# A change to a kernel

A Trainium2 kernel in Tile for eight cores. Each change is traced through the code before it is run; then its result is given, and at the end why.

## The inputs

From the reference program:

~~~python
kernel_name = 'mk_cond_resid_d1_seqx_r2_e96b3f'
_drawn_inputs = setup_float32
def setup_float32(seed: int=0):
    np.random.seed(seed)
    _w = jnp.asarray
    def _rec_inputs():
        import jax
        import jax.numpy as jnp
        _rk = jax.random.key(0)
        x = -0.0003929 + 0.9999 * jax.random.normal(jax.random.fold_in(_rk, 1), (128, 128, 512), jnp.float32)
        _lenS = 128 - jax.random.randint(jax.random.fold_in(_rk, 7), (128,), 0, max(1, 128 // 4) + 1, jnp.int32)
        _lenS2 = 128 - jax.random.randint(jax.random.fold_in(_rk, 8), (128,), 0, max(1, 128 // 4) + 1, jnp.int32)
        cond_2048 = 0.00782532 + 1.00527 * jax.random.normal(jax.random.fold_in(_rk, 11), (128, 1024), jnp.float32)
        return (x, cond_2048)
    x, cond_2048 = _rec_inputs()
    def _L0_cond_setup():
        import jax, jax.numpy as jnp
        import numpy as np
        B, S, D_MODEL, D_INNER, D_STATE = (4, 2048, 512, 1024, 16)
        key = jax.random.key(0)
        ks = jax.random.split(key, 12)
        inp = {'x': jax.random.normal(ks[0], (B, S, D_MODEL), jnp.float32), 't_emb': jax.random.normal(ks[1], (B, D_INNER), jnp.float32), 'W_in': jax.random.normal(ks[2], (2 * D_INNER, D_MODEL), jnp.float32) * 0.02, 'W_conv': jax.random.normal(ks[3], (D_INNER, 1, 4), jnp.float32) * 0.1, 'b_conv': jnp.zeros((D_INNER,), jnp.float32), 'ln_g': jnp.ones((D_INNER,), jnp.float32), 'ln_b': jnp.zeros((D_INNER,), jnp.float32), 'W_xproj': jax.random.normal(ks[4], (3 * D_STATE, D_INNER), jnp.float32) * 0.02, 'W_dt': jax.random.normal(ks[5], (D_STATE, D_STATE), jnp.float32) * 0.01, 'b_dt': jax.random.uniform(ks[6], (D_STATE,), jnp.float32) * 0.1, 'A_log': jax.random.normal(ks[7], (D_STATE,), jnp.float32) * 0.1, 'D': jnp.ones((D_INNER,), jnp.float32) * 0.1, 'W_out': jax.random.normal(ks[8], (D_MODEL, D_INNER), jnp.float32) * 0.02}
        return inp
    _L0_cond_all = _L0_cond_setup()
    _L0_cond_in = {k: v for k, v in _L0_cond_all.items() if k in ('W_in', 'W_conv', 'b_conv', 'ln_g', 'ln_b', 'W_xproj', 'W_dt', 'b_dt', 'A_log', 'D', 'W_out')}
    del _L0_cond_all
    return {'x': x, 'cond_2048': cond_2048, 'L0_cond_W_in': _L0_cond_in['W_in'], 'L0_cond_W_conv': _L0_cond_in['W_conv'], 'L0_cond_b_conv': _L0_cond_in['b_conv'], 'L0_cond_ln_g': _L0_cond_in['ln_g'], 'L0_cond_ln_b': _L0_cond_in['ln_b'], 'L0_cond_W_xproj': _L0_cond_in['W_xproj'], 'L0_cond_W_dt': _L0_cond_in['W_dt'], 'L0_cond_b_dt': _L0_cond_in['b_dt'], 'L0_cond_A_log': _L0_cond_in['A_log'], 'L0_cond_D': _L0_cond_in['D'], 'L0_cond_W_out': _L0_cond_in['W_out']}
def setup_float32(seed=0):
    import zlib
    import numpy as np
    out = dict(_drawn_inputs(seed))
    spreads = {'L0_cond_b_conv': (0.0, 0.1),
     'L0_cond_ln_g': (1.0, 0.2),
     'L0_cond_ln_b': (0.0, 0.1),
     'L0_cond_D': (0.10000000149011612, 0.6)}
    factors = {'L0_cond_W_dt': 34.564, 'L0_cond_b_dt': 27.367, 'L0_cond_A_log': 8.0}
    for name, (base, spread) in spreads.items():
        noise = np.random.default_rng([zlib.crc32(name.encode()), seed]).standard_normal(out[name].shape)
        drawn = base * np.exp(spread * noise) if base else spread * noise
        out[name] = jnp.asarray(drawn.astype(out[name].dtype))
    for name, factor in factors.items():
        out[name] = (out[name] * factor).astype(out[name].dtype)
    return out
def setup_inputs():
    return {k: jnp.asarray(v).astype(jnp.bfloat16) for k, v in setup_float32(0).items()}
~~~

## The kernel

This version passes the check below.

~~~python
from contextlib import ExitStack
import ml_dtypes
import numpy as np
import concourse.bass as bass
from concourse import mybir
from concourse.dve_ops import TENSOR_ADD_SAT
F32 = mybir.dt.float32
F16 = mybir.dt.float16
BF16 = mybir.dt.bfloat16
ACT = mybir.ActivationFunctionType
ALU = mybir.AluOpType
NB = 16
S = 128
DM = 512
DI = 1024
TB = 16
NK = S // TB
PREFIX = "L0_cond_"
def input_shard_spec():
    eight = ("core_a", "core_b", "hbm")
    return {"x": (eight, None, None), "cond_2048": (eight, None)}
def _constants():
    p = np.arange(128)
    j, tq, b = p // 32, (p // 8) % 4, p % 8
    t = tq * 4 + j
    dp = np.zeros((128, 4, 128), np.float16)
    for s in range(4):
        dp[(p + 32 * s) % 128, s, p] = 1
    pi = np.zeros((128, 128), np.float32)
    pi[p, t * 8 + b] = 1
    m48 = np.zeros((128, 48), np.float32)
    m48[:32, :32] = np.eye(32)
    rep = np.zeros((128, 128), np.float32)
    rep[p[:16], :] = (np.arange(128)[None, :] % 16 == np.arange(16)[:, None])
    first = [("idb", np.eye(128)), ("piT", pi.T)]
    half = [
        ("dp", dp.reshape(128, 512)),
        ("mtok", b[:, None] == np.arange(8)),
        ("rt", t[:, None] == np.arange(16)),
        ("mbd", (p // 16)[:, None] == np.arange(8)),
        ("mt4", tq[:, None] == np.arange(4)),
        ("m32", (p % 32)[:, None] == np.arange(32)),
    ]
    brain = [
        ("pi", pi),
        ("m48", m48),
        ("rep", rep),
    ]
    return first, half, brain
def kernel(tc, ins, outs):
    nc = tc.nc
    ctx = ExitStack()
    with ctx:
        _body(ctx, tc, nc, ins, outs)
def _body(ctx, tc, nc, ins, outs):
    x, cond = ins["x"], ins["cond_2048"]
    W = {k[len(PREFIX):]: v for k, v in ins.items() if k.startswith(PREFIX)}
    out = outs[0]
    cst = ctx.enter_context(tc.sbuf_pool(name="cst", bufs=1))
    wrk = ctx.enter_context(tc.sbuf_pool(name="wrk", bufs=2))
    hp = ctx.enter_context(tc.sbuf_pool(name="hp", bufs=16))
    pu = ctx.enter_context(tc.psum_pool(name="pu", bufs=3))
    pb = ctx.enter_context(tc.psum_pool(name="pb", bufs=2))
    C = {}
    parts3 = _constants()
    def load_const(i, nm, dt, npdt, eng):
        arr = np.concatenate([np.asarray(v, np.float32) for _, v in parts3[i]], axis=1).astype(npdt)
        t_ = cst.tile(list(arr.shape), dt, name="k_" + nm)
        eng.dma_start(out=t_[:], in_=nc.inline_tensor(arr, name="c_" + nm)[:])
        o = 0
        for n, v in parts3[i]:
            C[n] = t_[:, o:o + v.shape[1]]
            o += v.shape[1]
    early = [True]
    flip = [0]
    def bank(dtype=F32):
        n = 512 if dtype == F32 else 1024
        if early[0]:
            flip[0] += 1
            if flip[0] % 5 > 1:
                return pu.tile([128, 2 * n], dtype, name="u", tag="u")[:, 0:n]
        return pb.tile([128, n], dtype, name="bank", tag="bank")[:, :]
    WT = []
    def fetch_win(r):
        wt = hp.tile([128, 2, DM], BF16, name="wt", tag="h0", bufs=16)
        nc.sync.dma_start(out=wt[:], in_=W["W_in"][r * 128:(r + 2) * 128, :].rearrange("(a p) d -> p a d", p=128))
        WT.append((r, wt))
    ones = hp.tile([128, 128], F16, name="ones", tag="h1", bufs=16)
    nc.vector.memset(ones[:], 1.0)
    gb = cst.tile([128, DI], BF16, name="gb")
    nc.vector.memset(gb[:], 0.0)
    half = cst.tile([128, 2], F32, name="half")
    nc.vector.memset(half[:], 0.5)
    warm = cst.tile([128, 2], F32, name="warm")
    load_const(0, "ci", BF16, ml_dtypes.bfloat16, nc.sync)
    idb = C["idb"]
    wcr = hp.tile([8, 512], BF16, name="wcr", tag="h1", bufs=16)
    nc.scalar.dma_start(out=wcr[:], in_=W["W_conv"][:, :, :].rearrange("(o p) a q -> o (p a q)", p=128))
    load_const(1, "ch", F16, np.float16, nc.gpsimd)
    dp = C["dp"].rearrange("p (s n) -> p s n", s=4)
    fetch_win(0)
    xs = [wrk.tile([128, 2, DM], BF16, name="x", tag="x", bufs=5)]
    xq = x[:, :, :].rearrange("(g b) t d -> b t g d", g=2)
    for b, eng in enumerate((nc.scalar, nc.gpsimd, nc.sync, nc.scalar, nc.gpsimd, nc.sync, nc.scalar, nc.gpsimd)):
        eng.dma_start(out=xs[0][b::8, :, :], in_=xq[b, 0:TB])
    fetch_win(2)
    cnd = hp.tile([16, DI], BF16, name="cnd", tag="h1", bufs=16)
    nc.gpsimd.dma_start(out=cnd[:], in_=cond[:, :])
    vrow = hp.tile([24, 128], BF16, name="vrow", tag="h1", bufs=16)
    for i, n in enumerate(("ln_g", "ln_b", "b_conv")):
        nc.scalar.dma_start(out=vrow[8 * i:8 * i + 8, :], in_=W[n][:].rearrange("(o p) -> o p", p=128))
    nc.scalar.activation(warm[:], half[:], ACT.Silu)
    fetch_win(4)
    fetch_win(6)
    load_const(2, "cb", BF16, ml_dtypes.bfloat16, nc.sync)
    wx = hp.tile([48, DI], BF16, name="wx", tag="h1", bufs=16)
    nc.sync.dma_start(out=wx[:], in_=W["W_xproj"][:, :])
    nc.sync.dma_start(out=C["m48"][32:48, 32:48], in_=W["W_dt"][:, :].rearrange("a b -> b a"), allow_slow_non_contiguous=True)
    small = cst.tile([16, 2], BF16, name="small")
    nc.sync.dma_start(out=small[:, 0:1], in_=W["b_dt"][:].unsqueeze(1), allow_slow_non_contiguous=True)
    nc.sync.dma_start(out=small[:, 1:2], in_=W["A_log"][:].unsqueeze(1), allow_slow_non_contiguous=True)
    nc.gpsimd.dma_start(out=gb[16:17, :], in_=W["ln_g"][:].unsqueeze(0))
    nc.gpsimd.dma_start(out=gb[17:18, :], in_=W["ln_b"][:].unsqueeze(0))
    winT = cst.tile([128, 4, 2 * DI], BF16, name="winT")
    woutT = cst.tile([128, 8, DM], BF16, name="woutT")
    dbc = cst.tile([128, DI], BF16, name="dbc")
    nc.gpsimd.dma_start(out=dbc[:], in_=W["D"][:].partition_broadcast(128))
    xdr = [nc.dram_tensor(f"xrel{k}", [2, 128, DM], BF16) for k in range(NK)]
    def relay_x(k):
        if k < NK:
            for g in range(2):
                nc.sync.dma_start(out=xdr[k][g].rearrange("(t b) d -> b t d", b=8), in_=x[g * 8:g * 8 + 8, k * TB:(k + 1) * TB, :])
    def load_x(k):
        t_ = wrk.tile([128, 2, DM], BF16, name="x", tag="x", bufs=5)
        nc.sync.dma_start(out=t_[:], in_=xdr[k][:, :, :].rearrange("g p d -> p g d"))
        xs.append(t_)
    relay_x(1)
    wp = cst.tile([128, 8, 49], F16, name="wp")
    nc.vector.memset(wp[:], 1.0)
    zero16 = cst.tile([128, 16], F32, name="zero16")
    nc.vector.memset(zero16[:], 0.0)
    minus1 = cst.tile([128, 2, 16], F32, name="minus1")
    nc.vector.memset(minus1[:], -1.0)
    xr = cst.tile([128, 8, 2, 19, 8], F16, name="xr")
    nc.gpsimd.memset(xr[:, :, :, 0:3, :].rearrange("p c g t b -> p (c g) (t b)"), 0.0)
    NW = 2
    WYs, MSs = [], []
    for i in range(NW):
        ms = cst.tile([128, 2, 128], F16, name=f"ms{i}")
        nc.gpsimd.memset(ms[:], 0.0)
        MSs.append(ms)
        wy = cst.tile([128, 2, 16, 32], F16, name=f"wy{i}")
        nc.gpsimd.memset(wy[:], 0.0)
        WYs.append(wy)
    hzero = hp.tile([128, DI], F16, name="h", tag="h1", bufs=16)
    nc.gpsimd.memset(hzero[:], 0.0)
    cvec = cst.tile([128, 56], F32, name="cvec")
    lng, lnb, bcv = cvec[:, 0:8], cvec[:, 8:16], cvec[:, 16:24]
    teT = cst.tile([128, 8, 2, 8], F32, name="teT")
    diagw = cst.tile([128, 8, 4, 128], F16, name="diagw")
    dg = cst.tile([128, 8, 128], F16, name="dg")
    mt4 = cst.tile([128, 4], F32, name="mt4")
    wraw = cst.tile([128, 8, 48], F16, name="wraw")
    srow = cst.tile([128, 2, 48], F32, name="srow")
    bda = cst.tile([128, 2], F32, name="bda")
    bB = hp.tile([128, 8, 128], F16, name="bB", tag="h1", bufs=16)
    def turn_win():
        r, wt = WT.pop(0)
        pt = bank(BF16)
        for a in range(2):
            for kd in range(4):
                nc.tensor.transpose(pt[:, (kd * 2 + a) * 128:(kd * 2 + a + 1) * 128], wt[:, a, kd * 128:(kd + 1) * 128], idb)
        if early[0] and r % 4:
            nc.vector.tensor_copy(out=winT[:, :, r * 128:(r + 2) * 128], in_=pt.rearrange("p (k c) -> p k c", k=4))
        else:
            nc.scalar.copy(out=winT[:, :, r * 128:(r + 2) * 128], in_=pt.rearrange("p (k c) -> p k c", k=4))
    def warm_up():
        ps = bank()
        for _ in range(9):
            nc.tensor.matmul(ps, lhsT=ones[:], rhs=ones[:].unsqueeze(1).to_broadcast([128, 4, 128]), start=True, stop=True)
    def taps():
        pt = bank(BF16)
        for q in range(4):
            nc.tensor.transpose(pt[:, 8 * q:8 * q + 8], wcr[:].rearrange("o (p q) -> o q p", q=4)[:, q, :], idb[0:8, 0:8])
        nc.vector.tensor_copy(out=cvec[:, 24:56], in_=pt[:, 0:32])
    def diagonals(c):
        for q in range(4):
            nc.vector.tensor_scalar(out=diagw[:, c, q, :], in0=dp[:, 0, :], scalar1=cvec[:, 24 + q * 8 + c:25 + q * 8 + c], scalar2=None, op0=ALU.mult)
    def embedding():
        pt = bank(BF16)
        for c in range(8):
            nc.tensor.transpose(pt[:, 16 * c:16 * c + 16], cnd[:, c * 128:(c + 1) * 128], idb[0:16, 0:16])
        nc.vector.tensor_copy(out=teT[:].rearrange("p c g b -> p (c g b)"), in_=pt[:, 0:128])
    def vectors():
        pt = bank(BF16)
        nc.tensor.transpose(pt[:, 0:24], vrow[:], idb[0:24, 0:24])
        nc.vector.tensor_copy(out=cvec[:, 0:24], in_=pt[:, 0:24])
        nc.vector.tensor_copy(out=mt4[:], in_=C["mt4"])
        nc.gpsimd.tensor_copy(out=bB[:], in_=lnb.unsqueeze(2).to_broadcast([128, 8, 128]))
        for c in range(8):
            nc.gpsimd.tensor_tensor(out=dg[:, c, :], in0=dp[:, 0, :], in1=lng[:, c:c + 1].to_broadcast([128, 128]), op=ALU.mult)
    def project_weights():
        wps = bank()
        for c in range(8):
            nc.tensor.matmul(wps[:, c * 48:(c + 1) * 48], lhsT=wx[:, c * 128:(c + 1) * 128], rhs=C["m48"][0:48, :], start=True, stop=True)
        nc.vector.tensor_copy(out=wraw[:], in_=wps[:, 0:384].rearrange("p (c m) -> p c m", c=8))
        nc.vector.tensor_tensor(out=wp[:, :, 0:48], in0=wraw[:], in1=lng.unsqueeze(2).to_broadcast([128, 8, 48]), op=ALU.mult)
    def more_weights():
        srp = bank()
        for c in range(8):
            nc.tensor.matmul(srp[:, 0:48], lhsT=ones[:], rhs=wp[:, c, 0:48], start=(c == 0), stop=(c == 7))
        for c in range(8):
            nc.tensor.matmul(srp[:, 64:112], lhsT=bB[:, c, :], rhs=wraw[:, c, :], start=(c == 0), stop=(c == 7))
        nc.vector.tensor_copy(out=srow[:], in_=srp[:, 0:128].rearrange("p (a m) -> p a m", a=2)[:, :, 0:48])
        bap = bank()
        nc.tensor.matmul(bap[:, 0:2], lhsT=C["rep"][0:16, :], rhs=small[:], start=True, stop=True)
        nc.vector.tensor_copy(out=bda[:, 0:1], in_=bap[:, 0:1])
        nc.scalar.activation(bda[:, 1:2], bap[:, 1:2], ACT.Tanh)
        nc.vector.tensor_scalar(out=bda[:, 1:2], in0=bda[:, 1:2], scalar1=-0.01, scalar2=None, op0=ALU.mult)
    def piece(pe, act=0.0, pool=0.0, need=None, mark=None):
        return pe, act, pool, need, mark
    def late_weights():
        for r in range(8, 16, 2):
            fetch_win(r)
        wts = []
        for r in range(4):
            wt = hp.tile([128, DI], BF16, name="wt", tag="h0", bufs=16)
            nc.sync.dma_start(out=wt[:], in_=W["W_out"][r * 128:(r + 1) * 128, :])
            wts.append(wt)
        for _ in range(4):
            yield piece(0.55, 0.95)
            turn_win()
        for r in range(4):
            yield piece(0.55, 0.95)
            pt = bank(BF16)
            for c in range(8):
                nc.tensor.transpose(pt[:, c * 128:(c + 1) * 128], wts[r][:, c * 128:(c + 1) * 128], idb)
            nc.scalar.copy(out=woutT[:, :, r * 128:(r + 1) * 128], in_=pt.rearrange("p (c m) -> p c m", c=8))
    ST = {}
    def front(k):
        st = ST[k] = {}
        yield piece(0.55, 0.95, need=("x", k), mark=("xT", k))
        if k == 0:
            warm_up()
            turn_win()
            taps()
        pt = bank(BF16)
        for kd in range(4):
            for g in range(2):
                nc.tensor.transpose(pt[:, (kd * 2 + g) * 128:(kd * 2 + g + 1) * 128], xs[k][:, g, kd * 128:(kd + 1) * 128], C["piT"])
        xT = st["xT"] = wrk.tile([128, 4, 2, 128], BF16, name="xT", tag="xT", bufs=4)
        if k == 0:
            nc.vector.tensor_copy(out=xT[:].rearrange("p a b c -> p (a b c)"), in_=pt)
        else:
            nc.scalar.copy(out=xT[:].rearrange("p a b c -> p (a b c)"), in_=pt)
        if k == 0:
            diagonals(0)
            diagonals(1)
            embedding()
        xc = st["xc"] = wrk.tile([128, 8, 2, 224], F16, name="xc", tag="xc", bufs=2)
        def conv(cp):
            ps = bank()
            for a in range(2):
                c = cp * 2 + a
                for g in range(2):
                    for q in range(4):
                        nc.tensor.matmul(ps[:, a * 256 + g * 128:a * 256 + (g + 1) * 128], lhsT=diagw[:, c, q, :],
                                         rhs=xr[:, c, g, q:q + 16, :].rearrange("p (u j) b -> p j u b", j=4), start=(q == 0), stop=(q == 3))
            for a in range(2):
                c = cp * 2 + a
                nc.scalar.activation(xc[:, c, :, 96:224], ps[:, a * 256:(a + 1) * 256].rearrange("p (g n) -> p g n", g=2), ACT.Silu, bias=bcv[:, c:c + 1])
            if k == 0:
                for a in range(2):
                    c = cp * 2 + a
                    nc.gpsimd.tensor_copy(out=xc[:, c, :, 0:96], in_=xc[:, c, :, 128:224])
            elif cp == 3:
                nc.scalar.dma_start(out=xc[:, :, :, 0:96].rearrange("p c g n -> p (c g) n"), in_=xc[:, :, :, 128:224].rearrange("p c g n -> p (c g) n"))
        for cp in range(4):
            if k == 0:
                if cp < 3:
                    turn_win()
                if cp == 1:
                    vectors()
            yield piece(-0.58, need=("xT", k))
            ps = bank()
            for a in range(2):
                c = cp * 2 + a
                o = ps[:, a * 256:(a + 1) * 256]
                for kd in range(4):
                    for g in range(2):
                        nc.tensor.matmul(o[:, g * 128:(g + 1) * 128], lhsT=winT[:, kd, c * 128:(c + 1) * 128], rhs=xT[:, kd, g, :].rearrange("p (j u b) -> p u j b", u=4, j=4), start=(kd == 0 and g == 0 and a == 0), stop=(kd == 3), skip_group_check=True)
                if a == 0:
                    yield piece(0.58, 0.5, 1.1, mark=("xr", k, cp))
            dst = xr[:, cp * 2:cp * 2 + 2, :, 3:19, :].rearrange("p c g t b -> p (c g) t b")
            src = ps.rearrange("p (e t b) -> p e t b", e=4, t=16)
            emb = teT[:, cp * 2:cp * 2 + 2].rearrange("p c g b -> p (c g) b").unsqueeze(2).to_broadcast([128, 4, 16, 8])
            if early[0]:
                nc.vector.tensor_tensor(out=dst, in0=src, in1=emb, op=ALU.add)
                if k == 0 and cp < 3:
                    diagonals(2 * cp + 2)
                    diagonals(2 * cp + 3)
            else:
                nc.scalar.copy(out=dst, in_=src)
                nc.gpsimd.tensor_tensor(out=dst, in0=dst, in1=emb, op=ALU.add)
            if cp:
                yield piece(1.1, 0.75, need=("xr", k, cp - 1))
                conv(cp - 1)
        yield piece(1.1, 0.75, need=("xr", k, 3), mark=("xc", k))
        if k == 0:
            project_weights()
            more_weights()
        conv(3)
        yield piece(1.4, 0.2, 0.45, need=("xc", k), mark=("pr", k))
        ps = bank()
        psv = ps.rearrange("p (g n) -> p g n", g=2)
        for g in range(2):
            for c in range(8):
                for j in range(4):
                    blk = xc[:, c, g, 96 + 32 * j:128 + 32 * j]
                    nc.tensor.matmul(psv[32 * j:32 * j + 32, g, 0:32], lhsT=blk, rhs=blk, start=(c == 0 and g == 0), stop=(c == 7), skip_group_check=True)
            for c in range(8):
                nc.tensor.matmul(psv[:, g, 32:81], lhsT=xc[:, c, g, 96:224], rhs=wp[:, c, :], start=False, stop=(c == 7), skip_group_check=True)
        pr = st["pr"] = wrk.tile([128, 2, 81], F32, name="pr", tag="pr", bufs=1)
        nc.scalar.copy(out=pr[:], in_=psv[:, :, 0:81])
        if k + 1 < NK:
            nc.gpsimd.tensor_copy(out=xr[:, :, :, 0:3, :].rearrange("p c g t b -> p (c g) (t b)"),
                                  in_=xr[:, :, :, 16:19, :].rearrange("p c g t b -> p (c g) (t b)"))
    def back(k):
        st = ST[k]
        xc, pr = st["xc"], st["pr"]
        yield piece(0, 0, 0.3, need=("pr", k), mark=("a0", k))
        fast = early[0]
        ve = nc.vector if fast else nc.gpsimd
        e2 = wrk.tile([128, 2], F32, name="e2", tag="e2")
        junk = wrk.tile([128, 2, 32], F32, name="jd", tag="jd", bufs=1)
        if fast:
            for g in range(2):
                nc.vector.tensor_tensor_reduce(out=junk[:, g, :], in0=pr[:, g, 0:32], in1=C["m32"], scale=1.0 / DI, scalar=0.0, op0=ALU.mult, op1=ALU.add, accum_out=e2[:, g:g + 1])
        else:
            nc.gpsimd.tensor_tensor(out=junk[:], in0=pr[:, :, 0:32], in1=C["m32"].unsqueeze(1).to_broadcast([128, 2, 32]), op=ALU.mult)
        yield piece(0, 0.45, 2.2, need=("a0", k), mark=("b0", k))
        if not fast:
            for g in range(2):
                nc.scalar.activation(junk[:, g, :], junk[:, g, :], ACT.Copy, scale=1.0 / DI, accum_out=e2[:, g:g + 1])
        sv = wrk.tile([128, 4, 2], F32, name="sv", tag="sv")
        ms = MSs[k % NW]
        ve.tensor_scalar(out=sv[:, 0, :], in0=pr[:, :, 80], scalar1=-1.0 / DI, scalar2=1.0, op0=ALU.mult, op1=ALU.mult)
        ve.tensor_tensor(out=sv[:, 3, :], in0=sv[:, 0, :], in1=sv[:, 0, :], op=ALU.mult)
        ve.tensor_tensor(out=sv[:, 3, :], in0=e2[:], in1=sv[:, 3, :], op=ALU.subtract)
        ve.tensor_scalar(out=sv[:, 3, :], in0=sv[:, 3, :], scalar1=0.0, scalar2=1e-5, op0=ALU.max, op1=ALU.add)
        nc.gpsimd.tensor_tensor(out=sv[:, 1, :], in0=sv[:, 3, :], in1=half[:], op=ALU.pow)
        wide = [128, 2, 48]
        q = wrk.tile(wide, F32, name="q", tag="q")
        q2 = wrk.tile(wide, F32, name="q2", tag="q2")
        ve.tensor_tensor(out=q[:], in0=srow[:, 0, :].unsqueeze(1).to_broadcast(wide), in1=sv[:, 0, :].unsqueeze(2).to_broadcast(wide), op=ALU.mult)
        ve.tensor_tensor(out=q[:], in0=q[:], in1=pr[:, :, 32:80], op=ALU.add)
        yield piece(0, 0, 1.8, need=("b0", k), mark=("b1", k))
        if fast:
            nc.vector.reciprocal(out=sv[:, 2, :], in_=sv[:, 1, :])
        else:
            nc.gpsimd.tensor_tensor(out=sv[:, 2, :], in0=sv[:, 1, :], in1=minus1[:, 0, 0:2], op=ALU.pow)
        ve.tensor_copy(out=ms[:, :, 16:19], in_=sv[:, 0:3, :].rearrange("p a g -> p g a"))
        ve.tensor_tensor(out=q2[:], in0=srow[:, 1, :].unsqueeze(1).to_broadcast(wide), in1=sv[:, 1, :].unsqueeze(2).to_broadcast(wide), op=ALU.mult)
        ve.tensor_tensor(out=q[:], in0=q[:], in1=q2[:], op=ALU.add)
        ve.tensor_tensor(out=q[:], in0=q[:], in1=sv[:, 2, :].unsqueeze(2).to_broadcast(wide), op=ALU.mult)
        yield piece(0.5, 0.6, need=("b1", k), mark=("b2", k))
        pm = bank()
        for gh in range(4):
            nc.tensor.matmul(pm[:, gh * 128:(gh + 1) * 128], lhsT=ms[:, gh // 2, :], rhs=dp[:, (4 - gh) % 4, :], start=True, stop=True)
        msT = wrk.tile([128, 512], F16, name="msT", tag="msT", bufs=1)
        nc.scalar.copy(out=msT[:], in_=pm)
        pr2 = bank()
        for gh in range(4):
            nc.tensor.matmul(pr2[:, gh:gh + 1], lhsT=dp[:, (4 - gh) % 4, :], rhs=ms[:, gh // 2, 18:19], start=True, stop=True)
        rs = wrk.tile([128, 4], F32, name="rs", tag="rs")
        nc.scalar.copy(out=rs[:], in_=pr2[:, 0:4])
        yield piece(1.1, 1.15, need=("b2", k))
        xn = st["xn"] = [wrk.tile([128, 2, 512], F16, name=f"xn{g}", tag=f"xn{g}", bufs=2) for g in range(2)]
        n2 = wrk.tile([128, 4], F32, name="n2", tag="n2")
        for gh in range(4):
            g, h = gh // 2, gh % 2
            ps = bank()
            for c4 in range(4):
                c = h * 4 + c4
                nc.tensor.matmul(ps[:, c4 * 128:(c4 + 1) * 128], lhsT=xc[:, c, g, (3 - gh) * 32:(3 - gh) * 32 + 128], rhs=dg[:, c, :], start=(c4 == 0), stop=False, skip_group_check=True)
            nc.tensor.matmul(ps, lhsT=msT[:, gh * 128:(gh + 1) * 128], rhs=gb[:, h * 512:(h + 1) * 512], start=False, stop=True, skip_group_check=True)
            nc.scalar.activation(xn[g][:, h, :], ps, ACT.Copy, scale=rs[:, gh:gh + 1])
            if gh == 1:
                yield piece(1.1, 2.45, need=("b2", k))
        for gh in range(4):
            g, h = gh // 2, gh % 2
            jk = wrk.tile([128, 512], BF16, name="jk", tag="jk", bufs=1)
            if fast and h:
                nc.vector.tensor_tensor_reduce(out=jk[:], in0=xn[g][:, h, :], in1=xn[g][:, h, :], scale=1.0, scalar=0.0, op0=ALU.mult, op1=ALU.add, accum_out=n2[:, gh:gh + 1])
            else:
                nc.scalar.activation(jk[:], xn[g][:, h, :], ACT.Square, accum_out=n2[:, gh:gh + 1])
            if gh == 1:
                yield piece(0, 1.4, mark=("b5", k))
        n2b = wrk.tile([128, 4], BF16, name="n2b", tag="n2b")
        nc.scalar.copy(out=n2b[:], in_=n2[:])
        yield piece(0.15, 0.1, 0.75, need=("b5", k), mark=("b6", k))
        pn = bank()
        for gh in range(4):
            nc.tensor.matmul(pn[:, gh // 2:gh // 2 + 1], lhsT=dp[:, gh, :], rhs=n2b[:, gh:gh + 1], start=(gh % 2 == 0), stop=(gh % 2 == 1))
        sB = wrk.tile([128, 2], F32, name="sB", tag="sB")
        nc.scalar.copy(out=sB[:], in_=pn[:, 0:2])
        nc.gpsimd.tensor_tensor(out=sB[:], in0=sB[:], in1=half[:], op=ALU.pow)
        yield piece(0, 0, 2.1, need=("b6", k), mark=("b7", k))
        ve.tensor_scalar(out=sB[:], in0=sB[:], scalar1=1.0, scalar2=1.0, op0=ALU.min, op1=ALU.mult)
        ve.tensor_tensor(out=q[:, :, 0:16], in0=q[:, :, 0:16], in1=sB[:].unsqueeze(2).to_broadcast([128, 2, 16]), op=ALU.mult)
        L = wrk.tile([128, 2, 3, 128], F16, name="L", tag="L", bufs=1)
        for g in range(2):
            ve.tensor_tensor(out=L[:, g, :, :].rearrange("p s (b d) -> p s b d", b=8),
                                    in0=q[:, g, :].rearrange("p (s d) -> p s d", s=3).unsqueeze(2).to_broadcast([128, 3, 8, 16]),
                                    in1=C["mtok"].unsqueeze(1).unsqueeze(3).to_broadcast([128, 3, 8, 16]), op=ALU.mult)
        yield piece(0.2, 0.6, need=("b7", k), mark=("b8", k))
        sc = bank()
        scp = sc[:, 0:96].rearrange("p (g s t) -> p g s t", g=2, s=3)
        for g in range(2):
            for s_ in range(3):
                nc.tensor.matmul(scp[:, g, s_, :], lhsT=L[:, g, s_, :], rhs=C["rt"], start=True, stop=True)
        av = wrk.tile([128, 2, 16], F32, name="av", tag="av")
        nc.scalar.activation(av[:], scp[:, :, 2, :], ACT.Tanh, bias=bda[:, 0:1])
        scv = wrk.tile([128, 2, 2, 16], F32, name="scv", tag="scv")
        nc.scalar.copy(out=scv[:], in_=scp[:, :, 0:2, :])
        nc.scalar.activation(av[:], av[:], ACT.Copy, scale=bda[:, 1:2], bias=1.0)
        yield piece(0, 0, 2.6, need=("b8", k), mark=("b9", k))
        P = st["P"] = wrk.tile([128, 2, 16], F32, name="P", tag="P")
        for g in range(2):
            init = 1.0 if k == 0 else ST[k - 1]["P"][:, g, 15:16]
            nc.vector.tensor_tensor_scan(out=P[:, g, :], data0=av[:, g, :], data1=zero16[:], initial=init, op0=ALU.mult, op1=ALU.add)
        rP = wrk.tile([128, 2, 16], F32, name="rP", tag="rP")
        nc.vector.reciprocal(out=rP[:], in_=P[:])
        BT = wrk.tile([128, 2, 16], F32, name="BT", tag="BT")
        ve.tensor_tensor(out=BT[:], in0=scv[:, :, 0, :], in1=rP[:], op=ALU.mult)
        Lt = wrk.tile([128, 2, 224], F16, name="Lt", tag="Lt", bufs=1)
        for g in range(2):
            for lo, n, j0 in ((96, 4, 0), (0, 3, 1)):
                ve.tensor_tensor(out=Lt[:, g, lo:lo + 32 * n].rearrange("p (j u b) -> p j u b", j=n, u=4),
                                        in0=BT[:, g, :].rearrange("p (u j) -> p j u", j=4)[:, j0:j0 + n, :].unsqueeze(3).to_broadcast([128, n, 4, 8]),
                                        in1=C["mbd"].unsqueeze(1).unsqueeze(1).to_broadcast([128, n, 4, 8]), op=ALU.mult)
        yield piece(0.5, 1.9, 1.8, need=("b9", k))
        pw = bank()
        for gh in range(4):
            nc.tensor.matmul(pw[:, gh * 128:(gh + 1) * 128], lhsT=Lt[:, gh // 2, (3 - gh) * 32:(3 - gh) * 32 + 128], rhs=dp[:, 0, :], start=True, stop=True)
        WU = st["WU"] = wrk.tile([128, 4, 4, 128], F16, name="WU", tag="WU")
        for u in range(4):
            nc.scalar.activation(WU[:, :, u, :], pw.rearrange("p (a n) -> p a n", a=4), ACT.Copy, scale=mt4[:, u:u + 1])
        st["wy"] = True
        hl = st["hl"] = wrk.tile([128, 2, 2, 16], F32, name="hl", tag="hl")
        ve.tensor_scalar(out=hl[:, 0], in0=rP[:], scalar1=10.0, scalar2=1.0, op0=ALU.mult, op1=ALU.mult)
        ve.tensor_scalar(out=hl[:, 1], in0=rP[:], scalar1=-10.0, scalar2=1.0, op0=ALU.mult, op1=ALU.mult)
        CP = wrk.tile([128, 2, 16], F32, name="CP", tag="CP")
        nc.gpsimd.tensor_tensor(out=CP[:], in0=scv[:, :, 1, :], in1=P[:], op=ALU.mult)
        WY = st["WY"] = WYs[k % NW]
        for g in range(2):
            for u in range(4):
                nc.gpsimd.tensor_tensor(out=WY[:, g, u * 4:u * 4 + 4, u * 8:u * 8 + 8],
                                        in0=CP[:, g, u * 4:u * 4 + 4].unsqueeze(2).to_broadcast([128, 4, 8]),
                                        in1=C["mbd"].unsqueeze(1).to_broadcast([128, 4, 8]), op=ALU.mult)
    def inject(k, t, g):
        st = ST[k]
        u_ = pu.tile([128, DI], F32, name="u", tag="u")
        for h in range(2):
            gh = g * 2 + h
            r = 32 * ((t + gh) % 4)
            nc.tensor.matmul(u_[:, h * 512:(h + 1) * 512], lhsT=st["WU"][r:r + 32, gh, t // 4, :], rhs=st["xn"][g][r:r + 32, h, :], start=True, stop=True)
        return u_
    def burst(k, t):
        return [inject(k, t, g) for g in range(2)]
    def scan(k, t, g, u_):
        st = ST[k]
        hs = st.setdefault("h", {})
        prev = hzero if (k == 0 and t == 0) else (hs[t - 1, g] if t else ST[k - 1]["h"][TB - 1, g])
        hn = hs[t, g] = hp.tile([128, DI], F16, name=f"h{g}", tag=f"h{g}", bufs=16)
        nc.vector.custom_op(TENSOR_ADD_SAT, out=hn[:], in0=prev[:], in1=u_[:], s0=st["hl"][:, 0, g, t:t + 1], s1=st["hl"][:, 1, g, t:t + 1])
    def scan_step(k, t, us):
        for g in range(2):
            scan(k, t, g, us[g])
    def make_xd(k, g, h):
        xd = ST[k].setdefault("xd", {})
        if h == 0:
            xd[g] = wrk.tile([128, 2, 512], F16, name=f"xd{g}", tag=f"xd{g}", bufs=1)
        nc.gpsimd.tensor_tensor(out=xd[g][:, h, :], in0=ST[k]["xn"][g][:, h, :], in1=dbc[:, h * 512:(h + 1) * 512], op=ALU.mult)
    evs = [nc.dram_tensor(f"ev{i}", [8, 128, 2 * DM], BF16) for i in range(NK - 1)]
    ov = out[:, :, :].rearrange("(r g b) (k t) d -> k r g t b d", r=8, g=2, k=NK)
    ovb = out[:, :, :].rearrange("(r g b) (k t) d -> k g b t r d", r=8, g=2, k=NK)
    def y_rows(ps, k, g, h, us, first, fresh=False):
        st = ST[k]
        if first:
            nc.tensor.matmul(ps, lhsT=dp[:, g * 2 + h, :], rhs=st["xd"][g][:, h, :], start=True, stop=False, skip_group_check=True)
        for u in us:
            for j in range(4):
                t = u * 4 + j
                nc.tensor.matmul(ps[32 * j:32 * j + 32, :], lhsT=st["WY"][:, g, t, :], rhs=st["h"][t, g][:, h * 512:(h + 1) * 512], start=(fresh and u == us[0]), stop=(u == us[-1]), skip_group_check=True)
    def first_y(k):
        st = ST[k]
        st["ya"] = []
        for g in range(2):
            for h in range(2):
                yield piece(1.0, 0.5, need=("xd", k, g))
                ps = bank()
                y_rows(ps, k, g, h, (0, 1), True)
                ya = wrk.tile([128, 512], F16, name="ya", tag="ya", bufs=5)
                nc.scalar.copy(out=ya[:], in_=ps)
                st["ya"].append(ya)
    def second_y(k):
        st = ST[k]
        st["yb"] = []
        for g in range(2):
            for h in range(2):
                yield piece(0.72, 0.5, 1.1, mark=("second", k, g, h))
                ps = bank()
                y_rows(ps, k, g, h, (2, 3), False, True)
                y2 = wrk.tile([128, 512], F16, name="y2", tag="y2", bufs=4)
                nc.scalar.copy(out=y2[:], in_=ps)
                ya = st["ya"][g * 2 + h]
                nc.gpsimd.tensor_tensor(out=ya[:], in0=ya[:], in1=y2[:], op=ALU.add)
    def gates(k, mult):
        st = ST[k]
        st["sg"] = []
        for g in range(2):
            sg = wrk.tile([128, 2, 512], BF16, name="sg", tag="sg")
            st["sg"].append(sg)
            for h in range(2):
                yield piece(1.0, 0.5, 1.1 if mult else 0, need=("xT", k), mark=("yb", k, g))
                ps = bank()
                for kd in range(4):
                    nc.tensor.matmul(ps, lhsT=st["xT"][:, kd, g, :], rhs=winT[:, kd, DI + h * 512:DI + (h + 1) * 512], start=(kd == 0), stop=(kd == 3))
                nc.scalar.activation(sg[:, h, :], ps, ACT.Silu)
                if mult:
                    yb = wrk.tile([128, 512], BF16, name="yb", tag="yb", bufs=5)
                    nc.gpsimd.tensor_tensor(out=yb[:], in0=st["ya"][g * 2 + h][:], in1=sg[:, h, :], op=ALU.mult)
                    st["yb"].append(yb)
    def turn_z(k, g):
        st = ST[k]
        pt = bank(BF16)
        for c in range(8):
            nc.tensor.transpose(pt[:, c * 128:(c + 1) * 128], st["yb"][g * 2 + c // 4][:, (c % 4) * 128:(c % 4 + 1) * 128], C["pi"])
        zT = wrk.tile([128, 8, 128], BF16, name="zT", tag="zT")
        st.setdefault("zT", {})[g] = zT
        return pt, zT[:].rearrange("p a b -> p (a b)")
    def project(k, g, ps, cs, residual):
        if residual:
            nc.tensor.matmul(ps, lhsT=idb, rhs=xs[k][:, g, :], start=True, stop=False)
        for c in cs:
            nc.tensor.matmul(ps, lhsT=ST[k]["zT"][g][:, c, :], rhs=woutT[:, c, :], start=(c == 0 and not residual), stop=(c == 7))
    def phase3(k):
        st = ST[k]
        yield from gates(k, True)
        for g in range(2):
            yield piece(0.55, 0.95, need=("yb", k, g), mark=("zT", k, g))
            pt, zf = turn_z(k, g)
            nc.scalar.copy(out=zf, in_=pt)
        st["ot"] = wrk.tile([128, 2, DM], BF16, name="ot", tag="ot")
        for g in range(2):
            yield piece(-1.08, need=("zT", k, g))
            ps = bank()
            project(k, g, ps, range(4), False)
            yield piece(1.08, 0.5, 1.1, mark=("ot", k))
            project(k, g, ps, range(4, 8), False)
            of = wrk.tile([128, DM], F32, name="of", tag="of", bufs=1)
            nc.scalar.copy(out=of[:], in_=ps)
            nc.gpsimd.tensor_tensor(out=st["ot"][:, g, :], in0=of[:], in1=xs[k][:, g, :], op=ALU.add)
    def gather(k):
        yield piece(0, need=("ot", k))
        ot, ev = ST[k]["ot"], evs[k]
        with tc.collective(replica_groups=[list(range(8))], shared_outs=[ev[:, :, :]], sems=1) as cc:
            (recv,) = cc.sems
            cc.remote_dma_broadcast_einops(ev[:, :, :], ot[:].rearrange("p g d -> p (g d)"), remote_sem=recv, repeat="R p f -> S R p f", strict_dest=False)
            cc.wait_inc(recv, 16, acquire=[ev[:, :, :]])
        for r in range(8):
            for g in range(2):
                nc.sync.dma_start(out=ov[k, r, g], in_=ev[r, :, g * DM:(g + 1) * DM].rearrange("(t b) d -> t b d", b=8))
    every = winT[:].rearrange("p a b -> p (a b)").rearrange("p (g r d) -> p g r d", g=2, r=8)
    def drain(*gens):
        gens = list(gens)
        while gens:
            for g_ in list(gens):
                if next(g_, None) is None:
                    gens.remove(g_)
    def chain(*gens):
        for g_ in gens:
            yield from g_
    class Clock:
        def __init__(self):
            self.pe = self.act = self.pool = 0.0
            self.ends = [0.0, 0.0, 0.0]
            self.banks = [0.0, 0.0]
            self.is_open = False
            self.marks = {}
        def start(self, piece, need=True):
            begin = self.pe
            if need and piece[3]:
                begin = max(begin, self.marks.get(piece[3], 0.0))
            return begin if self.is_open or not piece[0] else max(begin, self.banks[0])
        def run(self, piece):
            pe, act, pool, _, mark = piece
            begin = end = self.start(piece)
            if pe:
                self.pe = end = begin + abs(pe)
                self.is_open = pe < 0
            if act:
                self.act = end = max(self.act, end + 0.15) + act
            if pe > 0:
                self.banks = [self.banks[1], end + 0.15]
            if pool:
                self.pool = end = max(self.pool, end + 0.15) + pool
            if mark:
                self.marks[mark] = end + 0.15
        def inject(self, back, cost):
            self.pe = max(self.pe, self.ends[-back] + 0.1) + cost
            return self.pe
        def scan(self, ready, extra=0.0):
            self.ends = self.ends[1:] + [max(self.ends[-1], ready + 0.15) + 1.26 + extra]
    class Streams:
        def __init__(self, clock):
            self.clock = clock
            self.gens, self.open, self.spent = [], None, 0.0
        def add(self, gen, cost, head=0.0, side=False):
            first = next(gen, None)
            if first:
                self.gens.append([gen, head, (1.0 - head) / cost, side, first])
        def __bool__(self):
            return bool(self.gens)
        def step(self, deadline=None, side=True, only_side=False, only=None):
            gens = [self.open] if self.open else [e for e in self.gens if (e[3] if only_side else side or not e[3])]
            if only in gens:
                gens = [only]
            if not gens:
                return None
            def order(e_):
                wait = self.clock.start(e_[4]) - self.clock.start(e_[4], False) - 0.1
                if e_[4][2] and not e_[3]:
                    wait = max(wait, self.clock.pool - self.clock.pe - 2.0)
                return max(wait, 0.0), not e_[3], e_[1]
            e = min(gens, key=order)
            now = e[4]
            if deadline is not None and self.clock.start(now) + abs(now[0]) > deadline:
                return None
            self.clock.run(now)
            if not e[3]:
                self.spent += abs(now[0])
            e[1] += abs(now[0]) * e[2]
            self.open = e if now[0] < 0 else None
            e[4] = next(e[0], None)
            if e[4] is None:
                self.gens.remove(e)
            return "side" if e[3] and now[0] else True
    E = mybir.EngineType
    with tc.manual_schedule(engines={E.PE, E.DVE, E.Pool, E.Activation}):
        drain(front(0))
        load_x(1)
        relay_x(2)
        chain_ = back(0)
        next(chain_)
        f1 = front(1)
        next(f1)
        fill = {1: 1, 3: 1, 5: 1, 7: 1, 8: 1, 9: 1, 10: 1}
        n = 0
        while True:
            more = next(chain_, None)
            for _ in range(fill.get(n, 0)):
                next_f1 = next(f1, None)
            if more is None:
                break
            n += 1
        early[0] = False
        clock = Clock()
        def resumed(first, gen):
            yield first
            yield from gen
        us = burst(0, 0)
        ready = [clock.inject(1, 0.2), clock.inject(1, 0.2)]
        for k in range(NK - 1):
            streams = Streams(clock)
            if k == 0:
                load_x(2)
                relay_x(3)
                clock.marks["x", 2] = 4.0
            if k == 0:
                streams.add(chain(resumed(next_f1, f1), front(2)), 18.0)
                streams.add(late_weights(), 5.0)
                total = 18.0 + 5.0
            else:
                streams.add(chain(second_y(k - 1), phase3(k - 1), gather(k - 1)), 13.5)
                main = streams.gens[0]
                total = 14.5
                if k + 2 < NK:
                    streams.add(front(k + 2), 12.0)
                    total += 12.0
            total += 4.0
            side = None
            for t in range(TB):
                scan_step(k, t, us)
                for r in ready:
                    clock.scan(r)
                if t == TB // 2 and k + 3 < NK:
                    load_x(k + 3)
                    relay_x(k + 4)
                    clock.marks["x", k + 3] = clock.pe + 4.0
                if t == TB // 2:
                    streams.add(first_y(k), 4.0, 0.4)
                if side is None and ("pr", k + 1) in clock.marks:
                    side = back(k + 1)
                    streams.add(side, 4.0, 0.0, True)
                limit = 2
                while streams.spent < (t + 1) * total / TB + 2.0:
                    did = streams.step(clock.ends[-1] - 0.55, limit > 0)
                    if did is None:
                        break
                    limit -= did == "side"
                if t == 7 and k:
                    while ("second", k - 1, 1, 1) not in clock.marks:
                        assert streams.step(only=main)
                if t in (3, 4, 6, 7):
                    g, h = divmod((3, 4, 6, 7).index(t), 2)
                    make_xd(k, g, h)
                    clock.pool = max(clock.pool, clock.ends[-2]) + 1.1
                    clock.marks["xd", k, g] = clock.pool + 0.15
                if t == TB - 1:
                    while "wy" not in ST[k + 1]:
                        if side is None and ("pr", k + 1) in clock.marks:
                            side = back(k + 1)
                            streams.add(side, 4.0, 0.0, True)
                        did = streams.step(only_side=side is not None)
                        assert did
                us = burst(k + (t + 1) // TB, (t + 1) % TB)
                ready = [clock.inject(3, 0.2), clock.inject(2, 0.2)]
            while streams.step():
                pass
        k = NK - 1
        st = ST[k]
        st["yb"], st["ot"] = {}, wrk.tile([128, 2, DM], BF16, name="ot", tag="ot")
        half_t = TB // 2
        seq = [(t, g) for t in range(half_t) for g in range(2)] + [(t, g) for g in range(2) for t in range(half_t, TB)]
        queue = {seq[0]: us[0], seq[1]: us[1]}
        streams = Streams(clock)
        streams.add(chain(second_y(k - 1), phase3(k - 1), gather(k - 1)), 13.5)
        streams.add(gates(k, False), 4.0, 0.5)
        ys = {}
        cc_stack = ExitStack()
        def multiply(g, h):
            yb = wrk.tile([128, 512], BF16, name="yb", tag="yb", bufs=5)
            nc.vector.tensor_tensor(out=yb[:], in0=ys[g, h], in1=st["sg"][g][:, h, :], op=ALU.mult)
            st["yb"][g * 2 + h] = yb
        def finish_z(g):
            pt, zf = turn_z(k, g)
            nc.scalar.copy(out=zf[:, 0:512], in_=pt[:, 0:512])
            if g:
                nc.vector.tensor_copy(out=zf[:, 512:1024], in_=pt[:, 512:1024])
            else:
                nc.scalar.copy(out=zf[:, 512:1024], in_=pt[:, 512:1024])
        def finish_o(g):
            ps = bank()
            project(k, g, ps, range(8), True)
            nc.scalar.copy(out=st["ot"][:, g, :], in_=ps)
            cc.remote_dma_broadcast_einops(every[:, g], st["ot"][:, g, :], remote_sem=cc.sems[g], repeat="R p f -> S p R f")
        def store(g):
            cc.wait_inc(cc.sems[g], 16, acquire=[every[:, g]])
            for b in range(8):
                (nc.scalar if g and b % 2 else nc.sync).dma_start(out=ovb[k, g, b], in_=every[b::8, g])
        for i, (t, g) in enumerate(seq):
            scan(k, t, g, queue.pop((t, g)))
            clock.scan(ready.pop(0))
            if i + 2 < len(seq):
                queue[seq[i + 2]] = inject(k, *seq[i + 2])
                ready.append(clock.inject(2, 0.3))
            while streams.spent < (i + 1) * 17.5 / 20 + 1.0 and streams.step(clock.ends[-1] + 2.0 - 0.1):
                pass
            if i in (6, 9, 12, 15):
                j = (6, 9, 12, 15).index(i)
                make_xd(k, j // 2, j % 2)
            if i == 22:
                while streams.step():
                    pass
                cc = cc_stack.enter_context(tc.collective(replica_groups=[list(range(8))], shared_outs=[every], sems=2))
            if i in (23, 24):
                h = i - 23
                ys[0, h] = bank()
                y_rows(ys[0, h], k, 0, h, range(4), True)
            if i in (24, 25):
                multiply(0, i - 24)
            if i == 26:
                finish_z(0)
            if i == 28:
                finish_o(0)
            if i == 29:
                acc = pu.tile([128, DI], F32, name="u", tag="u")
                for h in range(2):
                    ys[1, h] = acc[:, h * 512:(h + 1) * 512]
                    y_rows(ys[1, h], k, 1, h, range(3), True)
        for h in range(2):
            y_rows(ys[1, h], k, 1, h, (3,), False)
        for h in range(2):
            multiply(1, h)
        finish_z(1)
        finish_o(1)
        store(0)
        store(1)
        cc_stack.close()
~~~

## The check

Each version is built for the chip and then run in the instruction-level simulator with its race detector on. The run must end, and the outputs must be finite and agree with the reference within bounds. A version can fail by a data race, a semaphore race, a deadlock, NaN or inf, wrong values, a read of memory that it has not written, or a refusal by the build. The simulator fills memory that was never written with NaN and refuses most reads of bytes that still belong to an earlier tile. Tile gives a tile its slot at its first write; tiles of one tag take their slots in the order in which the code first writes them, while other ready work may be reordered; a deadlock over slots is found when the kernel is built.

## Change 1, to the kernel above

~~~diff
--- before.py
+++ after.py
@@ -523,7 +523,7 @@
             sg = wrk.tile([128, 2, 512], BF16, name="sg", tag="sg")
             st["sg"].append(sg)
             for h in range(2):
-                yield piece(1.0, 0.5, 1.1 if mult else 0, need=("xT", k), mark=("yb", k, g))
+                yield piece(1.0, 0.5, 1.1 if mult else 0, need=("xT", k), mark=("yb", k, g, h))
                 ps = bank()
                 for kd in range(4):
                     nc.tensor.matmul(ps, lhsT=st["xT"][:, kd, g, :], rhs=winT[:, kd, DI + h * 512:DI + (h + 1) * 512], start=(kd == 0), stop=(kd == 3))
@@ -549,7 +549,7 @@
         st = ST[k]
         yield from gates(k, True)
         for g in range(2):
-            yield piece(0.55, 0.95, need=("yb", k, g), mark=("zT", k, g))
+            yield piece(0.55, 0.95, need=("yb", k, g, 1), mark=("zT", k, g))
             pt, zf = turn_z(k, g)
             nc.scalar.copy(out=zf, in_=pt)
         st["ot"] = wrk.tile([128, 2, DM], BF16, name="ot", tag="ot")
@@ -699,7 +699,11 @@
                     load_x(k + 3)
                     relay_x(k + 4)
                     clock.marks["x", k + 3] = clock.pe + 4.0
-                if t == TB // 2:
+                if t in (5, 6, 8, 9) and k:
+                    g, h = divmod((5, 6, 8, 9).index(t), 2)
+                    while ("yb", k - 1, g, h) not in clock.marks:
+                        assert streams.step(only=main)
+                if t == (9 if k else 8):
                     streams.add(first_y(k), 4.0, 0.4)
                 if side is None and ("pr", k + 1) in clock.marks:
                     side = back(k + 1)
@@ -710,8 +714,9 @@
                     if did is None:
                         break
                     limit -= did == "side"
-                if t == 7 and k:
-                    while ("second", k - 1, 1, 1) not in clock.marks:
+                if t in (2, 3, 5, 6) and k:
+                    g, h = divmod((2, 3, 5, 6).index(t), 2)
+                    while ("second", k - 1, g, h) not in clock.marks:
                         assert streams.step(only=main)
                 if t in (3, 4, 6, 7):
                     g, h = divmod((3, 4, 6, 7).index(t), 2)
~~~

### Trace

1. The diff, hunk by hunk.
 - `gates`: the mark becomes `("yb", k, g, h)`. A Clock key only.
 - `phase3`: `need=("yb", k, g, 1)`. A Clock key only.
 - Main loop: for k ≥ 1, forced steps of `main` at t = 5, 6, 8, 9 until a gate piece is marked; `first_y(k)` joins at t = 9 (t = 8 for k = 0). Touches tags ya, yb, sg, bank, xd.
 - Main loop: the forced `second_y(k - 1)` pieces move from t = 7 to t = 2, 3, 5, 6. Touches ya, y2, bank, WY, h.

2. Do the marks fit together? `Clock.run` stores a mark in `step`, and `e[4] = next(e[0], None)` then runs the body after that yield, so a mark seen by a `while` means that the body has been emitted. The old key `("yb", k, g)` was used in `phase3` only, and that line changes with it. The last section's `gates(k, False)` writes `("yb", 7, g, h)`, which nobody needs. A key that is missing costs 0.0 through `marks.get`. The keys agree.

3. Can a forced loop fail its assert or spin? `main = streams.gens[0]` is set for k ≥ 1, and both loops test k. `main` yields four second pieces in order (0,0), (0,1), (1,0), (1,1), then four gates in the same order. At t = 2 only (0,0) is demanded; at t = 5 gate (0,0) is demanded before second (1,0) is tested, so once that loop ends all four second pieces and one gate have been emitted. Where `front(k + 2)` is open after `piece(-0.58)`, `gens = [self.open]`, `only in gens` is false, and the open piece is finished first. No deadline is passed, so `step` returns True or "side". Each loop ends with its mark, before `main` is exhausted.

4. Does emission now read anything not yet written? Take k = 1, t = 2: `second_y(0)` reads `st["h"][8..15, g]`, `ST[0]["WY"]` and `st["ya"]`. All 16 scans of k = 0 were emitted, and `while streams.step(): pass` emptied `first_y(0)`, which filled `ya`. `st["yb"]` is made at the start of `second_y`. Gate (0,0) at t = 5 reads `st["xT"]` from `front(0)` and `st["ya"][0]` after its add on Pool. k = 4 and k = 6 look the same, since each iteration drains. Every name has a writer.

5. Could ya, with 5 slots, lock up? `first_y(k)` writes four tiles; its second needs the slot of `ya(k - 1)[0]`, whose last reader is the multiply of gate (0,0). At t = 9 the order in the text is: loop until `("yb", k - 1, 1, 1)`, then `streams.add(first_y(k), ...)`. All four multiplies thus precede the first new ya in program order on Pool, and ACT's copy waits only on earlier work. k = 0 has no earlier ya and keeps t = 8. This is closed by the placement of that `while` ahead of the `add`.

6. The other tags under the new order.
 - y2 (4): each is read at once by a Pool add.
 - yb (5) and sg (2): the readers of `k - 2` were drained an iteration before.
 - xd (1): `make_xd(k)` at t = 3, 4, 6, 7 overwrites xd(k-1), read by `first_y(k - 1)`, drained. `first_y(k)` at t = 9 follows all four writes.
 - h (16 each): `scan(k, 8, g)` takes the slot of h(k-1)[8], read last by `second_y(k - 1)`, now emitted by the end of t = 6. `first_y(k)` reads h(k)[0..7], replaced only in iteration k+1, after the drain.
 - bank (2): in the main loop's streams for k ≥ 1, filled and evacuated within one piece, or across an open pair that `self.open` keeps together.
 No tile's first write waits on later code here.

7. WY is a fixed buffer, not a rotating tag: `WYs[k % NW]` with NW = 2, so the last piece of `back(k + 1)` overwrites what `second_y(k - 1)` reads. If emitted first, values would be wrong without any race. The Clock times that piece: a0 0.6, b0 3.7, b1 5.8, b2 7.2, two scaled copies to about 12.1, b5 13.6, b6 15.1, b7 17.5, b8 18.6, b9 21.5. Against 2.52 per t with the deadline `clock.ends[-1] - 0.55`, it comes near t = 8. Second (1,1) is now forced by t = 6, earlier than before. The forced loop takes `main` only, so it cannot pull the side stream forward, and the margin grows.

8. pr has one slot: could `front(k + 2)` write pr before `back(k + 1)` has emitted its read in b0? b0 starts near 0.6 of iteration k, while the front has roughly 10 units of PE work ahead of its pr piece. Forced `main` pieces raise `clock.pe` and delay the front further. pr(k+2) stays behind the read.

9. The last section has no edit, but inherits Clock state. sg has 2 slots, shared there by `gates(6, True)` and `gates(7, False)`. If all of sg7 were written before sg6 finished, ACT would wait on a multiply emitted much later: a deadlock. `order` prefers gates(7) when `clock.pool - clock.pe - 2.0` is positive for a piece with Pool work. With Pool not ahead at the start, two second pieces leave pool − pe at 3.72 − 1.44 = 2.28, so one gates(7) piece goes in. That is (0,0), writing sg7 g0 in one slot; PE advances by about 1.1 and the difference falls to about 1.2. Later pieces come about one per scan, PE moves 1.3 against Pool's 1.1, and the wait stays near 0, so progress decides: `main` reaches about 0.44 before its last gate, below 0.5. sg6 g0 and g1 use the second slot in turn, then sg7 g1.

10. Does the change push Pool ahead at that entry? In iteration 6 the streams hold 12.3 of `main` and 4.0 of `first_y`, with total 18.5 and no front. The target is reached near t = 12, and the forced steps bring `main`'s Pool work forward. What may be left for the drain is mostly `first_y(6)`, which has no Pool cost. back(7) ends its Pool work before t = 15. The entry is no worse, though this estimate by hand is not a full replay of the Clock.

11. PE, ACT and Pool neighbours: `manual_schedule` keeps their program order, and every moved instruction depends on earlier ones only. The Trainium skill's PSUM page makes an access to one bank × quadrant by two engines at once an error; the forced pieces get their banks from `bank()` as tiles, whose evacuation is tracked, so no raw sharing appears. Operands, shapes and start flags are unaltered. No SBUF or PSUM space is added.

12. `gather(k - 1)` may move in time. Its ev is one DRAM tensor per k, ot has two tiles, and every core runs the same order. `load_x(k + 3)` at t = 8 takes the x slot of x(k-2), whose reader `phase3(k - 2)` was drained in iteration k-1. Neither order affects the other.

13. Weighing: the riskiest new access is the second ya of `first_y(k)` over `ya(k - 1)[0]`, closed by `while ("yb", k - 1, g, h) not in clock.marks` ahead of the `add` at t = 9. The one residue is the Clock-dependent sg order in the last section, estimated safe. The forecast is a pass.

Verdict before the run: it passes the check (chance of passing: 86 in 100).

### Result

The version passed the check.

## Why change 1 passed

A near version deadlocked:

~~~text
concourse.bass_interp.DeadlockException: Deadlock detected!
Tile x_2768 (needed by I-2769, InstDMACopy from kernel.py::135) is waiting for a slot of tag 'x' (without tag= or offset=, a tile's tag is its name) of pool 'wrk' (bufs=5); all of that tag's slots are held by x_124, x_1258, x_2019, x_588, x_808.
Tile ya_2180 (needed by I-2181, InstTensorCopy from kernel.py::505) is waiting for a slot of tag 'ya' (without tag= or offset=, a tile's tag is its name) of pool 'wrk' (bufs=5); all of that tag's slots are held by ya_1437, ya_1524, ya_2033, ya_2114, ya_2168.
[cut]
~~~

From that version to this one:

~~~diff
--- before.py
+++ after.py
@@ -524,5 +524,5 @@
             st["sg"].append(sg)
             for h in range(2):
-                yield piece(1.0, 0.5, 1.1 if mult else 0, need=("xT", k), mark=("yb", k, g))
+                yield piece(1.0, 0.5, 1.1 if mult else 0, need=("xT", k), mark=("yb", k, g, h))
                 ps = bank()
                 for kd in range(4):
@@ -550,5 +550,5 @@
         yield from gates(k, True)
         for g in range(2):
-            yield piece(0.55, 0.95, need=("yb", k, g), mark=("zT", k, g))
+            yield piece(0.55, 0.95, need=("yb", k, g, 1), mark=("zT", k, g))
             pt, zf = turn_z(k, g)
             nc.scalar.copy(out=zf, in_=pt)
@@ -700,5 +700,9 @@
                     relay_x(k + 4)
                     clock.marks["x", k + 3] = clock.pe + 4.0
-                if t == TB // 2:
+                if t in (5, 6, 8, 9) and k:
+                    g, h = divmod((5, 6, 8, 9).index(t), 2)
+                    while ("yb", k - 1, g, h) not in clock.marks:
+                        assert streams.step(only=main)
+                if t == (9 if k else 8):
                     streams.add(first_y(k), 4.0, 0.4)
                 if side is None and ("pr", k + 1) in clock.marks:
~~~

The place that could break most easily is tag `ya`. It has 5 slots, and `first_y(k)` writes four tiles while four tiles of `first_y(k - 1)` wait for the multiplies in `gates(k - 1, True)`. One slot is spare, so the second, third and fourth new tiles need gates (0,0), (0,1) and (1,0).

`while ("yb", k - 1, g, h) not in clock.marks` emits all four gates by t = 9, before `if t == (9 if k else 8)` adds `first_y(k)`. The mark carries `h`, so each demand names one gate.

The near version added `first_y(k)` at `t == TB // 2` with no gate forced. Its message shows five `ya` tiles held and `ya_2180` waiting. By their numbers, `ya_1437` and `ya_1524` come before `x_2019`, the fifth `x` tile, which is loaded at t = 8 of k = 1, so they are old; the other three come after it and are new, so `ya_2180` is the fourth and was emitted ahead of gate (1,0). Its copy blocks ACT, on which that gate's Silu follows. The `x_2768` wait is likely a consequence.

By progress, `main` (4.88/13.5 = 0.36) goes before `first_y` (0.85). Likely the Pool term in `order` deferred the gates. The kernel before change 1 also adds at `t == TB // 2`; no line protected it, only Clock's order.

The rule comes from the code and message: where `manual_schedule` fixes the writing engine's order, the work on that engine that an old reader needs must be emitted before the write that needs that reader's slot.

On a chip. No chip run of this version is shown, and a pass in the simulator leaves that open.

The trace in hindsight. The forecast was right, and by the real cause. Step 5 decided it: four multiplies are emitted before the first new `ya`.



Recounted and correct: the piece times of step 7, the 9.6 units of PE work behind step 8's "roughly 10", 3.72 − 1.44 = 2.28 in step 9, and 12.3, 18.5 and t = 12 in step 10. Step 3's own facts force all four second pieces by t = 5, which is inside the t = 6 bound of steps 6 and 7.

Steps 7 to 10 rest on partial estimates of the Clock, not a replay. The pass settles their doubts, the `sg` order of step 9 included, for this emission order in the checker only.

To carry over. When a change moves where a cost-model scheduler may emit the writers of a rotating tag, count old live tiles plus new ones against `bufs`, and look for a line that emits each freeing reader before the write that needs its slot. An order chosen by estimated times alone is not such a line.
